# A change to a kernel

A Trainium2 kernel in Tile. Each change is traced through the code before it is run; then its result is given, and at the end why.

## The inputs

From the reference program:

~~~python
kernel_name = 'mk_gps_d2_gnn_r16_b4cb25'
~~~

The reference program's inputs, by name, type and shape:

~~~text
x: float32 [6250, 256]
src: int32 [106250]
dst: int32 [106250]
L0_gnn_W: float32 [256, 8, 32]
L0_gnn_att_src: float32 [8, 32]
L0_gnn_att_dst: float32 [8, 32]
L0_gnn_bias: float32 [256]
L0_mix_Wqkv: float32 [768, 256]
L0_mix_ln1_g: float32 [256]
L0_mix_ln1_b: float32 [256]
L0_mix_W1: float32 [256, 256]
L0_mix_b1: float32 [256]
L0_mix_W2: float32 [256, 256]
L0_mix_b2: float32 [256]
L0_mix_ln2_g: float32 [256]
L0_mix_ln2_b: float32 [256]
L0_ffn_router_w: float32 [8, 256]
L0_ffn_w1: float32 [8, 256, 256]
L0_ffn_b1: float32 [8, 256]
L0_ffn_w2: float32 [8, 256, 256]
L0_ffn_b2: float32 [8, 256]
L1_gnn_W1: float32 [4, 64, 256]
L1_gnn_a1: float32 [4, 128]
L1_gnn_W2: float32 [256, 256]
L1_gnn_a2: float32 [512]
L1_mix_W_qkv: float32 [256, 768]
L1_mix_b_qkv: float32 [768]
L1_mix_W_out: float32 [256, 256]
L1_mix_b_out: float32 [256]
L1_ffn_W1: float32 [256, 1024]
L1_ffn_b1: float32 [1024]
L1_ffn_Wg: float32 [1024, 8]
L1_ffn_bg: float32 [8]
L1_ffn_Wd: float32 [8, 1024, 256]
L1_ffn_bd: float32 [8, 256]
~~~

## The kernel

This version passes the check below. Parts that the changes do not touch are left out, as marked.

~~~python
import math
from contextlib import ExitStack
import concourse.bass as bass
import concourse.tile as tile
from concourse import mybir
from concourse._compat import with_exitstack
from concourse.masks import make_identity
F32 = mybir.dt.float32
F32R = mybir.dt.float32r
BF = mybir.dt.bfloat16
I32 = mybir.dt.int32
AF = mybir.ActivationFunctionType
# ... lines 13 to 16 left out
P = 128
N = 6250
D = 256
# ... lines 20 to 25 left out
NH = NT // NPC
CAP = NT * P
TW = 264
MT = 7 * P
EC = 831
CM = 2
CW = CM * P
SC0 = [16, 14, 10, 6, 3]
SC = [20, 16, 13]
SCM = max(SC0 + SC)
TM = max(2 * max(SC0), max(SC)) + 7
# ... lines 37 to 40 left out
    return bass.AP(tensor=ap.tensor, offset=ap.offset + offset, ap=[list(d) for d in dims])
# ... lines 42 to 44 left out
    def add(self, gen, first=False):
# ... lines 46 to 67 left out
def gps_kernel(ctx, tc, I, out, dbg=None):
    nc = tc.nc
    V, S_, G, TE, SP = nc.vector, nc.scalar, nc.gpsimd, nc.tensor, nc.sync
    dram = ctx.enter_context(tc.tile_pool(name="dram", bufs=1, space=DRAM))
    const = ctx.enter_context(tc.tile_pool(name="const", bufs=1))
    ps = ctx.enter_context(tc.tile_pool(name="ps", bufs=1, space=PSUM))
    def bank(tag):
        return ps.tile([P, 512], F32, tag=tag, bufs={"agg": 2, "at": 2, "sm": 1, "mm": 3}[tag], name=tag)
    ident = const.tile([P, P], F32, name="ident")
    make_identity(nc, ident)
# ... lines 78 to 110 left out
    table0 = dram.tile([2 * NP, TW], F32, name="table0")
    table1 = dram.tile([2 * NP, TW], F32, name="table1")
# ... lines 113 to 115 left out
    xn0 = [dram.tile([n * P, D], F32, name=f"xn0_{i}") for i, n in enumerate(SC0)]
    yb0 = [dram.tile([(2 * n + 7) * P, D], F32, name=f"yb0_{i}") for i, n in enumerate(SC0)]
# ... lines 118 to 120 left out
    ybuf = [dram.tile([(n + 7) * P, D], F32, name=f"ybuf_{i}") for i, n in enumerate(SC)]
    sp = ctx.enter_context(tc.tile_pool(name="sp", bufs=2))
    def cut(sizes):
        starts = [sum(sizes[:i]) for i in range(len(sizes))]
        return starts, [(b0 + i, min(CM, n - i)) for b0, n in zip(starts, sizes) for i in range(0, n, CM)]
# ... lines 126 to 130 left out
    def split(hi, lo, src):
        S_.activation(hi, src, AF.Copy)
        V.tensor_sub(lo, src, hi.bitcast(F32))
    def mm3(o, ah, al, bh, bl, start, stop):
        TE.matmul(o, ah, bh, start=start, stop=False)
        TE.matmul(o, ah, bl, start=False, stop=False)
        TE.matmul(o, al, bh, start=False, stop=stop)
    def stats(mv, x, n):
        st = sp.tile([P, CM, 6], F32, tag="bnst", bufs=2, name="bnst")
# ... lines 140 to 142 left out
    def rstd_of(r, nm, mv):
        S_.activation(r, mv[:, :, 1], AF.Sqrt, bias=eps5[:])
        V.reciprocal(r, r)
        V.scalar_tensor_tensor(nm, mv[:, :, 0], -1.0, r, op0=ALU.mult, op1=ALU.mult)
    def normed(o, x, r, nm, n):
        for j in range(n):
            S_.activation(o[:, j, :], x[:, j, :], AF.Identity, bias=nm[:, j:j + 1], scale=r[:, j:j + 1])
    def layernorm(o, x, n):
        mv = sp.tile([P, CM, 2], F32, tag="mv", bufs=2, name="mv")
        r = sp.tile([P, 2, CM], F32, tag="rstd", bufs=3, name="rstd")
        stats(mv, x, n)
        rstd_of(r[:, 0, :n], r[:, 1, :n], mv[:, :n])
        normed(o, x, r[:, 0], r[:, 1], n)
    def bcast_row(pool, name, src, width, q=None):
        t = pool.tile([P, width], F32, tag=name, name=name)
        (q or SP).dma_start(t[:], ap_of(src, 0, [[0, P], [1, width]]))
        return t
    def col_vec(pool, name, src, k):
        t = pool.tile([P, k], F32, tag=name, name=name)
        SP.dma_start(t[:], src.rearrange("(k p) -> p k", p=P))
        return t
    def kd(ap):
        return ap.rearrange("(k p) n -> p k n", p=P)
    def load_kd(pool, name, src, n, tag=None):
        t = pool.tile([P, 2, n], F32, tag=tag or name, name=name)
        SP.dma_start(t[:], kd(src))
        return t
    def split_w(pool, name, t, n):
        hi = pool.tile([P, 2, n], F32R, tag=name + "h", bufs=1, name=name + "h")
        lo = pool.tile([P, 2, n], F32R, tag=name + "l", bufs=1, name=name + "l")
        split(hi[:], lo[:], t)
        return hi, lo
    def fold(pool, dst, w, att, H):
        for k in range(2):
# ... lines 177 to 191 stand in the diff
    def load_nodes(t, src, b0, n):
        if b0 + n == NB and src is I["x"]:
            V.memset(t[:, n - 1, :], 0.0)
            SP.dma_start(t[:BL, n - 1, :], src[(NB - 1) * P:N, :])
            n -= 1
        if n:
            SP.dma_start(t[:, :n], rows_of(src, b0, n))
    def bc(v, n):
        return v[:, None, :].to_broadcast([P, n, D])
    def top(pl, n, masks, ws):
        sh = [P, n, 8]
        def t_(tag, w=8):
            return sp.tile([P, CM, w], F32, tag=tag, bufs=2, name=tag)[:, :n, :]
        l = t_("lg")
        m = t_("lm1", 1)
        V.tensor_reduce(out=m, in_=pl, axis=AX.X, op=ALU.max)
        V.tensor_tensor(out=l, in0=pl, in1=m.to_broadcast(sh), op=ALU.subtract)
        S_.activation(l, l, AF.Exp)
        s = t_("ls", 1)
        V.tensor_reduce(out=s, in_=l, axis=AX.X, op=ALU.add)
        V.reciprocal(s, s)
        V.tensor_tensor(out=l, in0=l, in1=s.to_broadcast(sh), op=ALU.mult)
# ... lines 214 to 224 left out
    def route(dp, masks, nb, stride):
        K = len(masks)
        T = K * nb + 7
# ... lines 228 to 235 left out
        pt_ = pw_[:, 256:]
        TE.matmul(pw_[:, :nb * 8], tri[:], mf, start=True, stop=True)
        TE.matmul(pt_[:, :nb * 8], onesb[:], mf, start=True, stop=True)
        tot = t_("tot", [P, 8, SCM])
        V.tensor_copy(tot[:, :, :nb], pt_[:, :nb * 8].rearrange("p (b e) -> p e b", e=8))
# ... lines 241 to 256 left out
        V.tensor_tensor(out=inc[:], in0=inc[:], in1=st[:, :, None].to_broadcast([P, 8, SCM]), op=ALU.add)
        V.tensor_tensor(out=inc[:, :, :nb], in0=inc[:, :, :nb],
                        in1=pw_[:, :nb * 8].rearrange("p (b e) -> p e b", e=8), op=ALU.add)
# ... lines 260 to 272 left out
        V.tensor_tensor(out=te[:, :T], in0=ntile[:, :T, None].to_broadcast([P, T, 7]),
                        in1=end[:, None, :7].to_broadcast([P, T, 7]), op=ALU.is_ge)
        tf = t_("tf", [P, TM])
        V.tensor_reduce(out=tf[:, :T], in_=te[:, :T], axis=AX.X, op=ALU.add)
        ti = t_("ti", [P, TM], I32, 2)
        V.tensor_scalar(ti[:, :T], tf[:, :T], float(stride), None, op0=ALU.mult)
        sel = t_("sel", [8, TM], F32R, 2)
        V.tensor_scalar(sel[:, :T], tf[:8, :T], iota_col[:8, 0:1], None, op0=ALU.is_equal)
        yield 3.0
        pp_ = bank("sm")
        for j in range(nb):
            for i in range(K):
# ... lines 285 to 287 left out
                V.tensor_scalar(kt[:, :T], ntile[:, :T], kf[:, i, j:j + 1], iota_col[:, 0:1],
                                op0=ALU.is_equal, op1=ALU.mult)
                V.tensor_scalar(kt[:, T:2 * T], ntile[:, :T], kf[:, i, j:j + 1], float(j),
                                op0=ALU.is_equal, op1=ALU.mult)
                TE.matmul(pp_[:, :2 * T], oh[:], kt[:, :2 * T],
# ... lines 293 to 296 left out
        node = t_("node", [P, TM], I32, 2)
# ... lines 298 to 300 left out
    def split8(pool, tw, name, src):
        t = tw.tile([8, D], F32, tag="b8", name="b8")
        SP.dma_start(t[:], src)
        hi = pool.tile([8, D], F32R, name=name + "h")
        lo = pool.tile([8, D], F32R, name=name + "l")
        split(hi[:], lo[:], t[:])
        return hi, lo
    def add_bias(o, sel, g, b):
        s_ = sel[:, g:g + 1].to_broadcast([8, P])
        TE.matmul(o, s_, b[0][:], start=False, stop=False)
        TE.matmul(o, s_, b[1][:], start=False, stop=True)
    def gathered(o, src, ix):
        G.indirect_dma_start(out=o, out_offset=None, in_=src, in_offset=bass.IndirectOffsetOnAxis(ap=ix, axis=0))
    src_p, dst_p = I["src"], I["dst"]
    def edge_ranges(pp):
# ... lines 316 to 348 left out
        V.tensor_reduce(out=cnt[:], in_=drf[:], axis=AX.X, op=ALU.add)
        ptr = pp.tile([P, 1], F32, name="ptr")
        V.scalar_tensor_tensor(ptr[:], q[:], float(EC), cnt[:], op0=ALU.mult, op1=ALU.add)
        pt_ = bank("sm")
# ... lines 353 to 357 left out
        pb = bank("sm")
# ... lines 359 to 407 left out
    GB = 7
    def edge_flags(pp, srcr, dsth, g):
# ... lines 410 to 413 left out
        node = pp.tile([P, GB], F32, tag="node", bufs=2, name="node")
# ... lines 415 to 417 left out
        V.tensor_tensor(out=srcx[:, bs, :], in0=srcr[:, bs, :], in1=kp.to_broadcast([P, GB, NT]), op=ALU.mult)
        x_ = pp.tile([P, GB], F32, tag="x_", bufs=2, name="x_")
        V.scalar_tensor_tensor(x_[:], ov[:], float(NP), on[:], op0=ALU.mult, op1=ALU.add)
        V.tensor_tensor(out=srcx[:, bs, 0], in0=srcx[:, bs, 0], in1=x_[:], op=ALU.add)
        df = pp.tile([P, GB, NT + 2], F32, tag="df", bufs=1, name="df")
        V.tensor_tensor(out=df[:], in0=dsth[:, bs, :], in1=kp.to_broadcast([P, GB, NT + 2]), op=ALU.mult)
        V.tensor_tensor(out=df[:], in0=df[:], in1=ov[:, :, None].to_broadcast([P, GB, NT + 2]), op=ALU.subtract)
# ... lines 425 to 484 left out
        V.tensor_reduce(out=ad, in_=pad[:, :NT * 3 * H].rearrange("p (t k h) -> p h t k", t=NT, k=3),
                        axis=AX.X, op=ALU.add)
        return ad, rmt
    def gat_scores(b, H, slope, rows, pre):
# ... lines 489 to 491 left out
        for h in range(NPC):
            hs = slice(h * NH, (h + 1) * NH)
            V.tensor_tensor(out=e[:, :, hs], in0=rows[h][:, :, D:D + H].rearrange("p t h -> p h t"),
                            in1=ad[:, :, hs], op=ALU.add)
        V.scalar_tensor_tensor(e, e, slope, e, op0=ALU.mult, op1=ALU.max)
# ... lines 497 to 510 left out
        V.tensor_tensor_scan(f2, rf2, e2, NEG, op0=ALU.add, op1=ALU.max)
# ... lines 512 to 522 left out
        pb = pc[:, 2 * P:2 * P + 2 * H]
        V.tensor_tensor(out=f, in0=f, in1=bk, op=ALU.max)
        V.tensor_tensor(out=bk, in0=fm[:, b:b + 1, :].to_broadcast(sh),
                        in1=pb[:, 0:H, None].to_broadcast(sh), op=ALU.add)
        V.tensor_tensor(out=f, in0=f, in1=bk, op=ALU.max)
        V.tensor_tensor(out=bk, in0=lm[:, b:b + 1, :].to_broadcast(sh),
                        in1=pb[:, H:2 * H, None].to_broadcast(sh), op=ALU.add)
        V.tensor_tensor(out=f, in0=f, in1=bk, op=ALU.max)
# ... lines 531 to 540 left out
    def gat_piece(b, h, H, r, pe, pa):
        w = D + H if H > 1 else 258
        hs = slice(h * NH, (h + 1) * NH)
        s = gp.tile([P, NH, P], F32, tag="s", bufs=3, name="s")
        V.tensor_tensor(out=s[:], in0=iota_bf[:, None, :].to_broadcast([P, NH, P]),
                        in1=rel[:, b, hs, None].to_broadcast([P, NH, P]), op=ALU.is_equal)
# ... lines 547 to 563 left out
    def overfull(table, adp, H, slope, den):
        with tc.tile_pool(name="ov", bufs=1) as op:
# ... lines 566 to 571 left out
            with tc.For_i(0, n, 1) as i:
# ... lines 573 to 589 left out
                pt_ = bank("sm")
# ... lines 591 to 630 left out
                o, r = t_("oo", TW), t_("or", H)
# ... lines 632 to 636 left out
                SP.dma_start(table[bass.ds(rn + NP, P), :], o[:])
# ... lines 638 to 641 left out
    def attention(table, adp, H, slope, done, filler, budget):
        rows = {b: gat_gather(table, b) for b in range(AHEAD)}
        pes = {0: gat_exp(0, H, slope, rows[0], gat_pre(adp, 0, H))}
        for b in range(NB):
# ... lines 646 to 652 left out
            pe = pes.pop(b)
            r = rows.pop(b)
# ... lines 655 to 667 left out
    wt = pro.tile([P, 2, 272], F32, tag="wld", bufs=1, name="wt")
    S_.dma_start(wt[:, :, :D], kd(I["L0_gnn_W"]))
    fold(pro, wt[:, :, 256:264], wt, bcast_row(pro, "att_s", I["L0_gnn_att_src"], D, S_), 8)
    fold(pro, wt[:, :, 264:272], wt, bcast_row(pro, "att_d", I["L0_gnn_att_dst"], D, S_), 8)
    w0h, w0l = split_w(pro, "w0", wt[:], 272)
    kvh = pro.tile([P, 2, 512], F32R, name="kvh")
    kvl = pro.tile([P, 2, 512], F32R, name="kvl")
    for i in range(2):
        cs = slice(i * D, (i + 1) * D)
        wt = pro.tile([P, 2, 272], F32, tag="wld", bufs=1, name="wkv")
        S_.dma_start(wt[:, :, :D], kd(I["L0_mix_WkvT"])[:, :, cs])
        split(kvh[:, :, cs], kvl[:, :, cs], wt[:, :, :D])
# ... lines 680 to 688 left out
    for ci in range(NC):
        b0, n = chunks[ci]
        normed(xs[:, b0:b0 + n], xs[:, b0:b0 + n], rs0[:, b0:b0 + n], nm0[:, b0:b0 + n], n)
        xh, xl = transp(pro, "pxt", xs[:, b0:b0 + n], n, 2)
        for j in range(n):
            b = b0 + j
            js = slice(j * P, (j + 1) * P)
            kr = BL if b == NB - 1 else P
            ph = bank("mm")
            for k in range(2):
                mm3(ph[:, :272], xh[:, k, js], xl[:, k, js], w0h[:, k, :], w0l[:, k, :], k == 0, k == 1)
            ht = pro.tile([P, 264], F32, tag="ht", bufs=2, name="ht")
            S_.activation(ht[:], ph[:, :264], AF.Copy)
            put_ad(adp0, b, ph, 264, 8)
            SP.dma_start(table0[b * P:(b + 1) * P, :], ht[:])
            pk = bank("mm")
            for k in range(2):
                mm3(pk[:, :512], xh[:, k, js], xl[:, k, js], kvh[:, k, :], kvl[:, k, :], k == 0, k == 1)
            ex = pro.tile([P, D], F32, tag="ex", bufs=2, name="ex")
            S_.activation(ex[:], pk[:, :D], AF.Exp)
            ke = pro.tile([P, D], F32, tag="ke", bufs=2, name="ke")
            V.tensor_scalar(ke[:], pk[:, :D], 0.0, None, op0=ALU.max)
            V.scalar_tensor_tensor(ke[:], ex[:], 1.0, ke[:], op0=ALU.min, op1=ALU.add)
            ve = ves[b % 2]
            S_.activation(ve[:, :, :P], pk[:, D:].rearrange("p (c n) -> p c n", c=2), AF.Copy)
# ... lines 714 to 720 left out
    for c in range(2):
        for h in range(4):
            r_ = slice(h * 32, (h + 1) * 32)
# ... lines 724 to 726 left out
    pro_cm.__exit__(None, None, None)
    overfull(table0, adp0, 8, 0.2, den0)
    with tc.tile_pool(name="w0", bufs=1, reuse_waits="tile") as wp, \
# ... lines 730 to 742 stand in the diff
        rt = load_kd(wp, "rt", I["L0_ffn_rT"], 8)
        w1e = wp.tile([P, 8, 2, D], F32, name="w1e")
        w2e = wp.tile([P, 8, 2, D], F32, name="w2e")
        for e in range(8):
            SP.dma_start(w1e[:, e], kd(I["L0_ffn_w1"][e]))
            SP.dma_start(w2e[:, e], kd(I["L0_ffn_w2"][e]))
        w1f = w1e[:].rearrange("p e k n -> p (e k n)")
# ... lines 750 to 760 stand in the diff
        accs = {}
        def mix0(ci):
            b0, n = chunks[ci]
            nt = n * P
            x = dp.tile([P, CM, D], F32, tag="cx", bufs=3, name="cx")
            accs[ci] = x
# ... lines 767 to 785 stand in the diff
                for c in range(2):
                    TE.matmul(pt_[:, c * 132:(c + 1) * 132], qt[:, c, j * P:(j + 1) * P], kvbd[:, c, :],
                              start=True, stop=True)
                pv = pt_[:, :264].rearrange("p (c n) -> p c n", c=2)
# ... lines 790 to 792 left out
                V.tensor_tensor(out=u[:, j, :].rearrange("p (c h d) -> p c h d", c=2, h=4),
                                in0=pv[:, :, :P].rearrange("p c (h d) -> p c h d", h=4),
                                in1=z[:, :, :, None].to_broadcast([P, 2, 4, 32]), op=ALU.mult)
# ... lines 796 to 825 stand in the diff
            j = b - chunks[ci][0]
            rd = sp.tile([P, 8], F32, tag="rd", bufs=2, name="rd")
            V.tensor_scalar(rd[:], pa[:, D:D + 8], 1e-16, None, op0=ALU.add)
# ... lines 829 to 843 left out
        def gate0(ci):
            acc = accs.pop(ci)
            b0, n = chunks[ci]
            nt = n * P
            s = at(sc00, b0)
            c0 = b0 - sc00[s]
            xn = dp.tile([P, CM, D], F32, tag="cxn", name="cxn2")
            layernorm(xn, acc, n)
# ... lines 852 to 863 stand in the diff
                for k in range(2):
                    TE.matmul(pl[:, j * 8:(j + 1) * 8], xT[:, k, j * P:(j + 1) * P], rt[:, k, :],
                              start=(k == 0), stop=(k == 1))
# ... lines 867 to 870 left out
            tot = sp.tile([P, CM, 1], F32, tag="ltot", bufs=2, name="ltot")
# ... lines 872 to 876 left out
            yield 1.0 * n
        def experts0(s):
            nb, bb = SC0[s], sc00[s]
# ... lines 880 to 920 stand in the diff
                acc = dp.tile([P, CM, D], F32, tag="cr", bufs=2, name="cr")
                SP.dma_start(acc[:, :n], rows_of(xr0, b0, n))
                for j in range(n):
                    for i in range(2):
                        yg = dp.tile([P, D], F32, tag="yg", bufs=3, name="yg")
                        gathered(yg[:], yb0[s][:], sli[:, i, b0 + j - bb:b0 + j - bb + 1])
                        V.scalar_tensor_tensor(acc[:, j, :], yg[:], pw[:, b0 + j, i:i + 1], acc[:, j, :],
                                               op0=ALU.mult, op1=ALU.add)
                SP.dma_start(rows_of(xmid, b0, n), acc[:, :n])
                mv = mv0[:, b0:b0 + n, :]
                stats(mv, acc, n)
                rstd_of(rs0[:, b0:b0 + n], nm0[:, b0:b0 + n], mv)
# ... lines 933 to 945 stand in the diff
                    SP.dma_start(table1[(b0 + j) * P:(b0 + j + 1) * P, :], ht[:])
                    yield .7 if j < n - 1 else -.7
        fl.add(mix0(0))
# ... lines 949 to 954 left out
    with tc.tile_pool(name="w1", bufs=1, reuse_waits="tile") as wp, \
            tc.tile_pool(name="g1", bufs=1, reuse_waits="tile") as gp:
        tw_cm = tc.tile_pool(name="tw1", bufs=2, reuse_waits="tile")
        tw = tw_cm.__enter__()
        wt = tw.tile([P, 2, 272], F32, tag="wld", bufs=1, name="wt2")
        SP.dma_start(wt[:, :, :D], kd(I["L1_gnn_W2T"]))
        fold(tw, wt[:, :, 256:257], wt, bcast_row(tw, "att_s1", I["L1_gnn_a2"][0:D], D), 1)
        fold(tw, wt[:, :, 257:258], wt, bcast_row(tw, "att_d1", I["L1_gnn_a2"][D:2 * D], D), 1)
        z2h, z2l = split_w(wp, "z2", wt[:, :, :258], 258)
        wq = tw.tile([P, 2, 3 * D], F32, bufs=1, name="wq1")
        SP.dma_start(wq[:], kd(I["L1_mix_W_qkv"]))
        wo = load_kd(wp, "wo", I["L1_mix_W_out"], D)
        mean = tw.tile([P, 4], F32, bufs=1, name="mean")
        for i in range(2):
            for k in range(2):
                c = 2 * i + k
                ws = wq[:, k, i * D:(i + 1) * D]
# ... lines 972 to 974 left out
        kv1h, kv1l = split_w(wp, "kv1", wq[:, :, D:], 512)
        q1h, q1l = split_w(wp, "q1", wq[:, :, :D], D)
        bk = bcast_row(wp, "bk1", I["L1_mix_b_qkv"][D:2 * D], D)
        mb = tw.tile([P, 2], F32, bufs=1, name="mb")
        V.tensor_reduce(out=mb[:, 0:1], in_=bk[:], axis=AX.X, op=ALU.add)
        V.tensor_scalar(mb[:, 0:1], mb[:, 0:1], 1.0 / D, None, op0=ALU.mult)
        V.tensor_scalar(bk[:], bk[:], mb[:, 0:1], None, op0=ALU.subtract)
        bq_r = bcast_row(tw, "bq_r", I["L1_mix_b_qkv"][0:D], D)
        V.tensor_reduce(out=mb[:, 1:2], in_=bq_r[:], axis=AX.X, op=ALU.add)
        V.tensor_scalar(mb[:, 1:2], mb[:, 1:2], 1.0 / D, None, op0=ALU.mult)
        bq = col_vec(wp, "bq1", I["L1_mix_b_qkv"][0:D], 2)
        V.tensor_scalar(bq[:], bq[:], mb[:, 1:2], None, op0=ALU.subtract)
        bv_r = bcast_row(wp, "bv_r", I["L1_mix_b_qkv"][2 * D:], D)
        bv_c = col_vec(tw, "bv_c", I["L1_mix_b_qkv"][2 * D:], 2)
        wvT = tw.tile([P, 2, D], F32, bufs=1, name="wvT")
        for k in range(2):
            pt_ = bank("mm")
            for c in range(2):
                TE.transpose(pt_[:, c * P:(c + 1) * P], wq[:, c, 2 * D + k * P:2 * D + (k + 1) * P], ident[:])
            S_.activation(wvT[:, k, :], pt_[:, :D], AF.Copy)
        wvo = tw.tile([P, 2, D], F32, bufs=1, name="wvo")
        for m in range(2):
            po = bank("mm")
            for k in range(2):
                TE.matmul(po[:, :D], wvT[:, k, m * P:(m + 1) * P], wo[:, k, :], start=(k == 0), stop=(k == 1))
            S_.activation(wvo[:, m, :], po[:, :D], AF.Copy)
        voh, vol = split_w(wp, "vo", wvo[:], D)
        bo = bcast_row(wp, "bo1", I["L1_mix_b_out"], D)
        po = bank("mm")
        for k in range(2):
            TE.matmul(po[:, :D], bv_c[:, k:k + 1].to_broadcast([P, P]), wo[:, k, :], start=(k == 0), stop=(k == 1))
        V.tensor_add(bo[:], bo[:], po[:, :D])
        tw_cm.__exit__(None, None, None)
        dp_cm = tc.tile_pool(name="d1", bufs=2, reuse_waits="tile")
        dp = dp_cm.__enter__()
        csq = wp.tile([P, 2], F32, name="csq")
        V.memset(csq[:], 0.0)
        kvs = wp.tile([P, 2, 258], F32, name="kvs")
        kvo = wp.tile([P, 2, 257], F32, name="kvo")
        def xnorm1(ci):
            b0, n = chunks[ci]
            x = dp.tile([P, CM, D], F32, tag="cx", bufs=2, name="cx1")
            SP.dma_start(x[:, :n], rows_of(xmid, b0, n))
            xn = dp.tile([P, CM, D], F32, tag="cxn", bufs=1, name="cxn1")
            normed(xn, x, rs0[:, b0:b0 + n], nm0[:, b0:b0 + n], n)
            return x, transp(dp, "xt", xn, n)
        def kv1():
            pkv = [bank("mm") for _ in range(2)]
            for ci in range(NC):
                b0, n = chunks[ci]
                x, (xh, xl) = xnorm1(ci)
                yield .25 * n
                k4 = []
                f4 = []
                for j in range(n):
                    kr = BL if b0 + j == NB - 1 else P
                    js = slice(j * P, (j + 1) * P)
                    pk = bank("mm")
                    for k in range(2):
                        mm3(pk[:, :512], xh[:, k, js], xl[:, k, js], kv1h[:, k, :], kv1l[:, k, :], k == 0, k == 1)
# ... lines 1035 to 1037 left out
                    f = sp.tile([P, 2], F32, tag="f1", bufs=2 * CM, name="f1")
                    S_.activation(k2[:], kc[:], AF.Square, accum_out=f[:, 0:1])
# ... lines 1040 to 1043 left out
                    S_.activation(ve[:, :D], pk[:, D:], AF.Copy, scale=f[:, 0:1])
                    V.tensor_copy(ve[:, D:D + 1], f[:, 0:1])
                    k2s = dp.tile([P, D], F32, tag="k2s", bufs=2 * CM, name="k2s")
                    S_.activation(k2s[:], k2[:], AF.Square)
# ... lines 1048 to 1052 left out
                    yield 2.2
# ... lines 1054 to 1060 left out
                yield .4 * n
# ... lines 1062 to 1070 left out
            for k in range(2):
                pt_ = bank("mm")
                for c in range(2):
                    TE.transpose(pt_[:, c * P:(c + 1) * P], kvs[:, c, k * P:(k + 1) * P], ident[:])
                S_.activation(kvT[:, k, :], pt_[:, :D], AF.Copy)
            V.memset(kvo[:, :, D:D + 1], 1.0)
            for m in range(2):
                po = bank("mm")
                for k in range(2):
                    TE.matmul(po[:, :D], kvT[:, k, m * P:(m + 1) * P], wo[:, k, :], start=(k == 0), stop=(k == 1))
                S_.activation(kvo[:, m, :D], po[:, :D], AF.Copy)
            yield 4.
        def mix1(ci):
            b0, n = chunks[ci]
            nt = n * P
            x, (xh, xl) = xnorm1(ci)
# ... lines 1087 to 1100 stand in the diff
                    TE.matmul(pn[:, j:j + 1], qq[:, m, j * P:(j + 1) * P], ones[:, 0:1], start=(m == 0), stop=(m == 1))
            nrm = sp.tile([P, CM], F32, tag="nrm", bufs=2, name="nrm")
            S_.activation(nrm[:, :n], pn[:, :n], AF.Sqrt)
            V.tensor_add(x[:, :n], x[:, :n], bc(bo, n))
            yield .4 * n
            for j in range(n):
                js = slice(j * P, (j + 1) * P)
                pt_ = bank("mm")
                for k in range(2):
                    TE.matmul(pt_[:, :257], q2[:, k, js], kvo[:, k, :], start=(k == 0), stop=(k == 1))
                f = sp.tile([P, 2], F32, tag="f2", bufs=2, name="f2")
                V.tensor_scalar(f[:, 0:1], pt_[:, D:D + 1], 1e-7, None, op0=ALU.add)
                V.reciprocal(f[:, 0:1], f[:, 0:1])
                V.tensor_scalar(f[:, 1:2], f[:, 0:1], nrm[:, j:j + 1], 1e-12, op0=ALU.mult, op1=ALU.max)
# ... lines 1115 to 1125 stand in the diff
            V.tensor_scalar(rd[:, :4], pa[:, D:D + 4], 1e-30, None, op0=ALU.max)
            V.reciprocal(rd[:, :4], rd[:, :4])
            t = dp.tile([P, 1, D], F32, tag="gt", bufs=2, name="gt1")
            V.tensor_tensor(out=t[:, 0, :].rearrange("p (h d) -> p h d", h=4),
                            in0=pa[:, :D].rearrange("p (h d) -> p h d", h=4),
                            in1=rd[:, :4, None].to_broadcast([P, 4, 64]), op=ALU.mult)
            ex = dp.tile([P, 1, D], F32, tag="gx", bufs=2, name="gx1")
            S_.activation(ex[:], t[:], AF.Exp)
            V.tensor_scalar(t[:], t[:], 0.0, -1.0, op0=ALU.max, op1=ALU.add)
            V.scalar_tensor_tensor(t[:], ex[:], 1.0, t[:], op0=ALU.min, op1=ALU.add)
# ... lines 1136 to 1142 stand in the diff
            put_ad(adp2, b, pz, 257, 1)
            SP.dma_start(table0[b * P:(b + 1) * P, :], zt[:])
        fl.add(kv1())
        for ci in range(NC):
# ... lines 1147 to 1152 left out
    with tc.tile_pool(name="w2", bufs=1, reuse_waits="tile") as wp, \
            tc.tile_pool(name="g2", bufs=1, reuse_waits="tile") as gp:
        dp_cm = tc.tile_pool(name="d2", bufs=1, reuse_waits="tile")
        dp = dp_cm.__enter__()
        f1h = wp.tile([P, 2, 1024], F32R, name="f1h")
        f1l = wp.tile([P, 2, 1024], F32R, name="f1l")
        for q_ in range(4):
            t = dp.tile([P, 2, D], F32, tag="hf", name="fwl")
            SP.dma_start(t[:], kd(I["L1_ffn_W1"])[:, :, q_ * D:(q_ + 1) * D])
            split(f1h[:, :, q_ * D:(q_ + 1) * D], f1l[:, :, q_ * D:(q_ + 1) * D], t[:])
        fb1 = col_vec(wp, "fb1", I["L1_ffn_b1"], 8)
        wg = wp.tile([P, 8, 8], F32, name="wg")
        SP.dma_start(wg[:], kd(I["L1_ffn_Wg"]))
        bg = bcast_row(wp, "bg", I["L1_ffn_bg"], 8)
        bd = split8(wp, dp, "bd", I["L1_ffn_bd"])
        wd = wp.tile([P, 8, 8, D], F32, name="wd")
        for e in range(8):
            SP.dma_start(wd[:, e], kd(I["L1_ffn_Wd"][e]))
        wdf = wd[:].rearrange("p e k n -> p (e k n)")
        accs = {}
        masks = {}
        def acc2(ci):
            b0, n = chunks2[ci]
            accs[ci] = dp.tile([P, CM, D], F32, tag="cx", bufs=3, name="cx2")
            SP.dma_start(accs[ci][:, :n], rows_of(xmix, b0, n))
        def gat2_done(b, pa):
# ... lines 1179 to 1187 left out
            if j == chunks2[ci][1] - 1:
                fl.add(gate(ci), True)
                s = at(sc0, b)
                if b == sc0[s] + SC[s] - 1:
# ... lines 1192 to 1202 stand in the diff
            b0, n = chunks2[ci]
            nt = n * P
            xn = dp.tile([P, CM, D], F32, tag="cxn", bufs=1, name="cxnf")
            layernorm(xn, acc, n)
            s = at(sc0, b0)
            c0 = b0 - sc0[s]
            SP.dma_start(rows_of(xn3[s], c0, n), xn[:, :n])
            SP.dma_start(rows_of(xres, b0, n), acc[:, :n])
            xh, xl = transp(dp, "xt", xn, n)
            yield .25 * n
            h = dp.tile([P, 8, CW], F32, tag="hf", name="hf")
            yield from hidden(h, xh, xl, nt)
# ... lines 1215 to 1219 left out
            lg = sp.tile([P, CM, 8], F32, tag="lgt", bufs=2, name="lgt")
# ... lines 1221 to 1225 left out
            yield 2.0 * n
        def experts(s):
            nb, bb = SC[s], sc0[s]
            T, sli, node, ti, sel = yield from route(dp, [masks.pop(s)], nb, 8 * D)
            xgs = {}
            def fetch(g):
                xgs[g] = dp.tile([P, CM, D], F32, tag="xg", bufs=2, name="xg")
                for i in range(min(CM, T - g)):
                    gathered(xgs[g][:, i, :], xn3[s][:], node[:, g + i:g + i + 1])
            fetch(0)
            yield 3.
            for g in range(0, T, CM):
                if g + CM < T:
                    fetch(g + CM)
                n = min(CM, T - g)
                xh, xl = transp(dp, "xt", xgs.pop(g), n)
# ... lines 1242 to 1258 stand in the diff
                gathered(yg[:], ybuf[s][:], sli[:, 0, j:j + 1])
                xr = dp.tile([P, D], F32, tag="xr", bufs=2, name="xr")
                SP.dma_start(xr[:], xres[b * P:(b + 1) * P, :])
# ... lines 1262 to 1264 left out
                yield -.5
# ... lines 1266 to 1269 left out
def layout(a):
# ... lines 1271 to 1273 left out
    o = {k: a[k] for k in (
        "x", "L0_gnn_bias", "L0_mix_b1", "L0_mix_b2", "L0_mix_ln1_g", "L0_mix_ln1_b", "L0_mix_ln2_g", "L0_mix_ln2_b",
# ... lines 1276 to 1283 left out
    o["L0_mix_WqT"] = a["L0_mix_Wqkv"][:D].T
    o["L0_mix_WkvT"] = a["L0_mix_Wqkv"][D:].T
    o["L0_mix_W1T"] = a["L0_mix_W1"].T
    o["L0_mix_W2T"] = a["L0_mix_W2"].T
    o["L0_ffn_rT"] = a["L0_ffn_router_w"].T
    o["L1_gnn_W1T"] = a["L1_gnn_W1"].reshape(D, D).T
    o["L1_gnn_a1s"] = a["L1_gnn_a1"][:, :64].reshape(D)
    o["L1_gnn_a1d"] = a["L1_gnn_a1"][:, 64:].reshape(D)
    o["L1_gnn_W2T"] = a["L1_gnn_W2"].T
# ... lines 1293 to 1307 left out
~~~

## The check

Each version is built for the chip and then run in the instruction-level simulator with its race detector on. The run must end, and the outputs must be finite and agree with the reference within bounds. A version can fail by a data race, a semaphore race, a deadlock, NaN or inf, wrong values, a read of memory that it has not written, or a refusal by the build. The simulator fills memory that was never written with NaN and refuses most reads of bytes that still belong to an earlier tile. Tile gives a tile its slot at its first write; tiles of one tag take their slots in the order in which the code first writes them, while other ready work may be reordered; a deadlock over slots is found when the kernel is built.

## Change 1, to the kernel above

~~~diff
--- before.py
+++ after.py
@@ -177,15 +177,20 @@
             pr = pool.tile([P, D], F32, tag="fold", name="fold")
             V.tensor_tensor(out=pr[:], in0=w[:, k, :D], in1=att[:], op=ALU.mult)
             V.tensor_reduce(out=dst[:, k, :], in_=pr[:].rearrange("p (h d) -> p h d", h=H), axis=AX.X, op=ALU.add)
-    def transp(pool, name, xt, n, bufs=1, w=None):
-        w = w or (CW if n > 1 else P)
-        hi = pool.tile([P, 2, w], F32R, tag=name + "h", bufs=bufs, name=name + "h")
-        lo = pool.tile([P, 2, w], F32R, tag=name + "l", bufs=bufs, name=name + "l")
+    def turn(xt, n):
+        pt_ = bank("mm")
         for k in range(2):
-            pt_ = bank("mm")
             for j in range(n):
-                TE.transpose(pt_[:, j * P:(j + 1) * P], xt[:, j, k * P:(k + 1) * P], ident[:])
-            split(hi[:, k, :n * P], lo[:, k, :n * P], pt_[:, :n * P])
+                TE.transpose(pt_[:, (k * n + j) * P:(k * n + j + 1) * P], xt[:, j, k * P:(k + 1) * P], ident[:])
+        return pt_[:, :2 * n * P].rearrange("p (k m) -> p k m", k=2)
+    def turned(pool, tag, xt, n, bufs=1):
+        o = pool.tile([P, 2, CW], F32, tag=tag, bufs=bufs, name=tag)
+        S_.activation(o[:, :, :n * P], turn(xt, n), AF.Copy)
+        return o
+    def transp(pool, name, xt, n, bufs=1):
+        hi = pool.tile([P, 2, CW], F32R, tag=name + "h", bufs=bufs, name=name + "h")
+        lo = pool.tile([P, 2, CW], F32R, tag=name + "l", bufs=bufs, name=name + "l")
+        split(hi[:, :, :n * P], lo[:, :, :n * P], turn(xt, n))
         return hi, lo
     def rows_of(ap, b0, n):
         return ap[b0 * P:(b0 + n) * P, :].rearrange("(j p) f -> p j f", p=P)
@@ -730,13 +735,19 @@
             tc.tile_pool(name="g0", bufs=1, reuse_waits="tile") as gp:
         tw_cm = tc.tile_pool(name="tw0", bufs=2, reuse_waits="tile")
         tw = tw_cm.__enter__()
-        qh, ql = split_w(wp, "q", load_kd(tw, "wq", I["L0_mix_WqT"], D, "wld")[:], D)
-        m1h, m1l = split_w(wp, "m1", load_kd(tw, "wm1", I["L0_mix_W1T"], D, "wld")[:], D)
+        wq = load_kd(wp, "wq", I["L0_mix_WqT"], D)
+        m1 = load_kd(wp, "wm1", I["L0_mix_W1T"], D)
         m2 = load_kd(wp, "wm2", I["L0_mix_W2T"], D)
         b1m = col_vec(wp, "b1m", I["L0_mix_b1"], 2)
-        b2m = bcast_row(wp, "b2m", I["L0_mix_b2"], D)
-        g1 = bcast_row(wp, "g1", I["L0_mix_ln1_g"], D)
-        be1 = bcast_row(wp, "be1", I["L0_mix_ln1_b"], D)
+        b2m = col_vec(wp, "b2m", I["L0_mix_b2"], 2)
+        g1 = col_vec(wp, "g1", I["L0_mix_ln1_g"], 2)
+        be1 = col_vec(wp, "be1", I["L0_mix_ln1_b"], 2)
+        V.tensor_add(be1[:], be1[:], b2m[:])
+        pb = bank("mm")
+        for m in range(2):
+            for k in range(2):
+                TE.matmul(pb[:, m:m + 1], m1[:, k, m * P:(m + 1) * P], b2m[:, k:k + 1], start=(k == 0), stop=(k == 1))
+        V.tensor_sub(b1m[:], b1m[:], pb[:, :2])
         g2 = bcast_row(wp, "g2", I["L0_mix_ln2_g"], D)
         be2 = bcast_row(wp, "be2", I["L0_mix_ln2_b"], D)
         gb = bcast_row(wp, "gb", I["L0_gnn_bias"], D)
@@ -750,11 +761,10 @@
         w2f = w2e[:].rearrange("p e k n -> p (e k n)")
         b1e = split8(wp, tw, "b1e", I["L0_ffn_b1"])
         b2e = split8(wp, tw, "b2e", I["L0_ffn_b2"])
-        wt = tw.tile([P, 2, 272], F32, tag="wld1", bufs=1, name="wt1")
-        SP.dma_start(wt[:, :, :D], kd(I["L1_gnn_W1T"]))
-        fold(tw, wt[:, :, 256:260], wt, bcast_row(tw, "att_s", I["L1_gnn_a1s"], D), 4)
-        fold(tw, wt[:, :, 260:264], wt, bcast_row(tw, "att_d", I["L1_gnn_a1d"], D), 4)
-        z1h, z1l = split_w(wp, "z1", wt[:, :, :264], 264)
+        z1 = wp.tile([P, 2, TW], F32, name="z1")
+        SP.dma_start(z1[:, :, :D], kd(I["L1_gnn_W1T"]))
+        fold(tw, z1[:, :, 256:260], z1, bcast_row(tw, "att_s", I["L1_gnn_a1s"], D), 4)
+        fold(tw, z1[:, :, 260:264], z1, bcast_row(tw, "att_d", I["L1_gnn_a1d"], D), 4)
         tw_cm.__exit__(None, None, None)
         dp_cm = tc.tile_pool(name="d0", bufs=1, reuse_waits="tile")
         dp = dp_cm.__enter__()
@@ -767,19 +777,20 @@
             load_nodes(x, I["x"], b0, n)
             xn = dp.tile([P, CM, D], F32, tag="cxn", name="cxn")
             normed(xn, x, rs0[:, b0:b0 + n], nm0[:, b0:b0 + n], n)
-            xh, xl = transp(dp, "xt", xn, n)
+            xT = turned(dp, "xT", xn, n)
             yield .25 * n
+            pq_ = bank("mm")
+            for m in range(2):
+                for k in range(2):
+                    TE.matmul(pq_[:, m * nt:(m + 1) * nt], wq[:, k, m * P:(m + 1) * P], xT[:, k, :nt],
+                              start=(k == 0), stop=(k == 1))
+            pq_ = pq_[:, :2 * nt].rearrange("p (m n) -> p m n", m=2)
+            ex = dp.tile([P, 2, CW], F32, tag="hm", name="exq")[:, :, :nt]
             qt = dp.tile([P, 2, CW], F32, tag="qt", name="qt")
-            for m in range(2):
-                pq_ = bank("mm")
-                for k in range(2):
-                    mm3(pq_[:, :nt], qh[:, k, m * P:(m + 1) * P], ql[:, k, m * P:(m + 1) * P],
-                        xh[:, k, :nt], xl[:, k, :nt], k == 0, k == 1)
-                ex = dp.tile([P, CW], F32, tag="he", bufs=2, name="exq")
-                S_.activation(ex[:, :nt], pq_[:, :nt], AF.Exp)
-                S_.activation(qt[:, m, :nt], pq_[:, :nt], AF.Relu)
-                V.scalar_tensor_tensor(qt[:, m, :nt], ex[:, :nt], 1.0, qt[:, m, :nt], op0=ALU.min, op1=ALU.add)
-                yield .33 * n
+            S_.activation(ex, pq_, AF.Exp)
+            S_.activation(qt[:, :, :nt], pq_, AF.Relu)
+            V.scalar_tensor_tensor(qt[:, :, :nt], ex, 1.0, qt[:, :, :nt], op0=ALU.min, op1=ALU.add)
+            yield .9 * n
             u = dp.tile([P, CM, D], F32, tag="u", name="u")
             for j in range(n):
                 pt_ = bank("mm")
@@ -796,30 +807,32 @@
                 yield .5
             V.tensor_add(u[:, :n], u[:, :n], xn[:, :n])
             layernorm(u, u, n)
-            V.tensor_mul(u[:, :n], u[:, :n], bc(g1, n))
-            V.tensor_add(u[:, :n], u[:, :n], bc(be1, n))
-            xh, xl = transp(dp, "xt", u, n)
+            x1 = dp.tile([P, 2, CW], F32, tag="xT", name="x1")
+            pt_ = turn(u, n)
+            for k in range(2):
+                S_.activation(x1[:, k, :nt], pt_[:, k, :], AF.Identity, scale=g1[:, k:k + 1], bias=be1[:, k:k + 1])
             yield .25 * n
-            hm = dp.tile([P, 2, CW], F32, tag="qt", name="hm")
+            ph_ = bank("mm")
+            hm = dp.tile([P, 2, CW], F32, tag="hm", name="hm")
             for m in range(2):
-                ph_ = bank("mm")
                 for k in range(2):
-                    mm3(ph_[:, :nt], m1h[:, k, m * P:(m + 1) * P], m1l[:, k, m * P:(m + 1) * P],
-                        xh[:, k, :nt], xl[:, k, :nt], k == 0, k == 1)
-                S_.activation(hm[:, m, :nt], ph_[:, :nt], AF.Gelu, bias=b1m[:, m:m + 1])
-                yield .33 * n
-            V.tensor_add(u[:, :n], u[:, :n], bc(b2m, n))
+                    TE.matmul(ph_[:, m * nt:(m + 1) * nt], m1[:, k, m * P:(m + 1) * P], x1[:, k, :nt],
+                              start=(k == 0), stop=(k == 1))
+                S_.activation(hm[:, m, :nt], ph_[:, m * nt:(m + 1) * nt], AF.Gelu, bias=b1m[:, m:m + 1])
+            yield .9 * n
+            py = bank("mm")
             for j in range(n):
-                py = bank("mm")
+                js = slice(j * P, (j + 1) * P)
                 for k in range(2):
-                    TE.matmul(py[:, :D], hm[:, k, j * P:(j + 1) * P], m2[:, k, :], start=(k == 0), stop=(k == 1))
-                V.tensor_add(u[:, j, :], u[:, j, :], py[:, :D])
-                yield .9
-            layernorm(u, u, n)
+                    TE.matmul(py[:, j * D:(j + 1) * D], hm[:, k, js], m2[:, k, :], start=(k == 0), stop=False)
+                for k in range(2):
+                    TE.matmul(py[:, j * D + k * P:j * D + (k + 1) * P], x1[:, k, js], ident[:],
+                              start=False, stop=(k == 1))
+            layernorm(u, py[:, :n * D].rearrange("p (j f) -> p j f", j=n), n)
             V.tensor_mul(u[:, :n], u[:, :n], bc(g2, n))
-            V.tensor_add(u[:, :n], u[:, :n], bc(be2, n))
+            V.tensor_add(x[:, :n], x[:, :n], bc(be2, n))
             V.tensor_add(x[:, :n], x[:, :n], u[:, :n])
-            yield 0.1
+            yield 1.3 * n
         def gat0_done(b, pa):
             ci = at([c[0] for c in chunks], b)
             acc = accs[ci]
@@ -852,12 +865,7 @@
             SP.dma_start(rows_of(xn0[s], c0, n), xn[:, :n])
             V.tensor_add(acc[:, :n], acc[:, :n], xn[:, :n])
             SP.dma_start(rows_of(xr0, b0, n), acc[:, :n])
-            xT = dp.tile([P, 2, CW], F32, tag="u", name="xTg")
-            for k in range(2):
-                pt_ = bank("mm")
-                for j in range(n):
-                    TE.transpose(pt_[:, j * P:(j + 1) * P], xn[:, j, k * P:(k + 1) * P], ident[:])
-                S_.activation(xT[:, k, :nt], pt_[:, :nt], AF.Copy)
+            xT = turned(dp, "xT", xn, n)
             yield .25 * n
             pl = bank("sm")
             for j in range(n):
@@ -880,41 +888,40 @@
             T, sli, node, ti, sel = yield from route(dp, masks.pop(s), nb, 2 * D)
             xg, hs = {}, {}
             def fetch(g):
-                xg[g] = dp.tile([P, D], F32, tag="xg", bufs=3, name="xg")
-                gathered(xg[g][:], xn0[s][:], node[:, g:g + 1])
-            def turned(t, tag):
-                pt_ = bank("mm")
-                for k in range(2):
-                    TE.transpose(pt_[:, k * P:(k + 1) * P], t[:, k * P:(k + 1) * P], ident[:])
-                o = dp.tile([P, 2, P], F32, tag=tag, bufs=2, name=tag)
-                S_.activation(o[:].rearrange("p k n -> p (k n)"), pt_[:, :D], AF.Copy)
-                return o
+                if g >= T:
+                    return
+                xg[g] = dp.tile([P, CM, D], F32, tag="xg", bufs=2, name="xg")
+                for i in range(min(CM, T - g)):
+                    gathered(xg[g][:, i, :], xn0[s][:], node[:, g + i:g + i + 1])
             def layer(t, w, r, b, g):
                 po = bank("mm")
-                for k in range(2):
-                    TE.matmul(po[:, :D], t[:, k, :], w[:, bass.ds(r + k * D, D)], start=(k == 0), stop=False)
-                add_bias(po[:, :D], sel, g, b)
-                return po
-            for g in range(2):
-                fetch(g)
+                for i in range(len(r)):
+                    o = po[:, i * D:(i + 1) * D]
+                    for k in range(2):
+                        TE.matmul(o, t[:, k, i * P:(i + 1) * P], w[:, bass.ds(r[i] + k * D, D)],
+                                  start=(k == 0), stop=False)
+                    add_bias(o, sel, g + i, b)
+                return po[:, :len(r) * D].rearrange("p (i f) -> p i f", f=D)
+            fetch(0)
             yield 3.0
-            for g in range(T + 1):
-                if g + 2 < T:
-                    fetch(g + 2)
+            for g in range(0, T + CM, CM):
+                fetch(g + CM)
                 if g < T:
-                    xT = turned(xg.pop(g), "xT")
-                    r = TE.value_load(ti[0:1, g:g + 1], min_val=0, max_val=7 * 2 * D)
+                    n = min(CM, T - g)
+                    xT = turned(dp, "exT", xg.pop(g), n)
+                    r = [TE.value_load(ti[0:1, g + i:g + i + 1], min_val=0, max_val=7 * 2 * D) for i in range(n)]
                     ph = layer(xT, w1f, r, b1e, g)
-                    h = dp.tile([P, D], F32, tag="eh", bufs=2, name="eh")
-                    S_.activation(h[:], ph[:, :D], AF.Gelu)
+                    h = dp.tile([P, CM, D], F32, tag="eh", bufs=2, name="eh")
+                    S_.activation(h[:, :n], ph, AF.Gelu)
                     hs[g] = h, r
                 if g:
-                    h, r = hs.pop(g - 1)
-                    py = layer(turned(h, "hT"), w2f, r, b2e, g - 1)
-                    y = dp.tile([P, D], F32, tag="ey", bufs=2, name="ey")
-                    S_.activation(y[:], py[:, :D], AF.Copy)
-                    SP.dma_start(yb0[s][(g - 1) * P:g * P, :], y[:])
-                yield -2.6
+                    h, r = hs.pop(g - CM)
+                    n = len(r)
+                    py = layer(turned(dp, "hT", h, n), w2f, r, b2e, g - CM)
+                    y = dp.tile([P, CM, D], F32, tag="ey", bufs=2, name="ey")
+                    S_.activation(y[:, :n], py, AF.Copy)
+                    SP.dma_start(rows_of(yb0[s], g - CM, n), y[:, :n])
+                yield -2.6 * CM
             for b0, n in chunks:
                 if not bb <= b0 < bb + nb:
                     continue
@@ -933,13 +940,12 @@
                 xn = dp.tile([P, CM, D], F32, tag="cxn", name="cxn3")
                 normed(xn, acc, rs0[:, b0:b0 + n], nm0[:, b0:b0 + n], n)
                 yield .5 * n
-                xh, xl = transp(dp, "xt", xn, n)
+                xT = turned(dp, "xT", xn, n)
                 yield .25 * n
                 for j in range(n):
                     ph = bank("mm")
                     for k in range(2):
-                        js = slice(j * P, (j + 1) * P)
-                        mm3(ph[:, :264], xh[:, k, js], xl[:, k, js], z1h[:, k, :], z1l[:, k, :], k == 0, k == 1)
+                        TE.matmul(ph[:, :TW], xT[:, k, j * P:(j + 1) * P], z1[:, k, :], start=(k == 0), stop=(k == 1))
                     ht = dp.tile([P, TW], F32, tag="ht", bufs=2, name="ht1")
                     S_.activation(ht[:], ph[:, :TW], AF.Copy)
                     put_ad(adp1, b0 + j, ph, 260, 4)
@@ -1087,14 +1093,15 @@
             yield .25 * n
             q2 = dp.tile([P, 2, CW], F32, tag="q2", bufs=1, name="q2")
             qq = dp.tile([P, 2, CW], F32, tag="qq", bufs=1, name="qq")
+            pq_ = bank("mm")
             for m in range(2):
-                pq_ = bank("mm")
                 ms = slice(m * P, (m + 1) * P)
                 for k in range(2):
-                    mm3(pq_[:, :nt], q1h[:, k, ms], q1l[:, k, ms], xh[:, k, :nt], xl[:, k, :nt], k == 0, k == 1)
-                S_.activation(q2[:, m, :nt], pq_[:, :nt], AF.Square, bias=bq[:, m:m + 1])
-                S_.activation(qq[:, m, :nt], q2[:, m, :nt], AF.Square)
-                yield .33 * n
+                    mm3(pq_[:, m * nt:(m + 1) * nt], q1h[:, k, ms], q1l[:, k, ms], xh[:, k, :nt], xl[:, k, :nt],
+                        k == 0, k == 1)
+                S_.activation(q2[:, m, :nt], pq_[:, m * nt:(m + 1) * nt], AF.Square, bias=bq[:, m:m + 1])
+            S_.activation(qq[:, :, :nt], q2[:, :, :nt], AF.Square)
+            yield .7 * n
             pn = bank("sm")
             for j in range(n):
                 for m in range(2):
@@ -1115,11 +1122,15 @@
                 V.reciprocal(f[:, 1:2], f[:, 1:2])
                 V.tensor_mul(f[:, 1:2], f[:, 1:2], f[:, 0:1])
                 V.scalar_tensor_tensor(x[:, j, :], pt_[:, :D], f[:, 1:2], x[:, j, :], op0=ALU.mult, op1=ALU.add)
-                po_ = bank("mm")
+                yield .7
+            po_ = bank("mm")
+            for j in range(n):
+                js = slice(j * P, (j + 1) * P)
                 for k in range(2):
-                    mm3(po_[:, :D], xh[:, k, js], xl[:, k, js], voh[:, k, :], vol[:, k, :], k == 0, k == 1)
-                V.tensor_add(x[:, j, :], x[:, j, :], po_[:, :D])
-                yield 1.6
+                    mm3(po_[:, j * D:(j + 1) * D], xh[:, k, js], xl[:, k, js], voh[:, k, :], vol[:, k, :],
+                        k == 0, k == 1)
+            V.tensor_add(x[:, :n], x[:, :n], po_[:, :n * D].rearrange("p (j f) -> p j f", j=n))
+            yield .9 * n
             SP.dma_start(rows_of(xmix, b0, n), x[:, :n])
         def gat1_done(b, pa):
             rd = sp.tile([P, 8], F32, tag="rd", bufs=2, name="rd1")
@@ -1136,7 +1147,7 @@
             xh, xl = transp(dp, "zt", t, 1, 2)
             pz = bank("mm")
             for k in range(2):
-                mm3(pz[:, :258], xh[:, k, :], xl[:, k, :], z2h[:, k, :], z2l[:, k, :], k == 0, k == 1)
+                mm3(pz[:, :258], xh[:, k, :P], xl[:, k, :P], z2h[:, k, :], z2l[:, k, :], k == 0, k == 1)
             zt = dp.tile([P, TW], F32, tag="zrow", bufs=2, name="zrow")
             S_.activation(zt[:, :257], pz[:, :257], AF.Copy)
             V.memset(zt[:, 257:], 1.0)
@@ -1192,11 +1203,13 @@
                     fl.add(experts(s))
         def hidden(h, xh, xl, nt):
             for m in range(8):
-                ph_ = bank("mm")
+                i = m % 2 * nt
+                if i == 0:
+                    ph_ = bank("mm")
                 ms = slice(m * P, (m + 1) * P)
                 for k in range(2):
-                    mm3(ph_[:, :nt], f1h[:, k, ms], f1l[:, k, ms], xh[:, k, :nt], xl[:, k, :nt], k == 0, k == 1)
-                S_.activation(h[:, m, :nt], ph_[:, :nt], AF.Gelu, bias=fb1[:, m:m + 1])
+                    mm3(ph_[:, i:i + nt], f1h[:, k, ms], f1l[:, k, ms], xh[:, k, :nt], xl[:, k, :nt], k == 0, k == 1)
+                S_.activation(h[:, m, :nt], ph_[:, i:i + nt], AF.Gelu, bias=fb1[:, m:m + 1])
                 yield .33 * nt / P
         def gate(ci):
             acc = accs.pop(ci)
@@ -1242,17 +1255,19 @@
                 yield .25 * n
                 h = dp.tile([P, 8, CW], F32, tag="hf", name="hx")
                 yield from hidden(h, xh, xl, n * P)
+                py = bank("mm")
                 for i in range(n):
                     r = TE.value_load(ti[0:1, g + i:g + i + 1], min_val=0, max_val=7 * 8 * D)
-                    py = bank("mm")
+                    o = py[:, i * D:(i + 1) * D]
                     for k in range(8):
-                        TE.matmul(py[:, :D], h[:, k, i * P:(i + 1) * P], wdf[:, bass.ds(r + k * D, D)],
+                        TE.matmul(o, h[:, k, i * P:(i + 1) * P], wdf[:, bass.ds(r + k * D, D)],
                                   start=(k == 0), stop=False)
-                    add_bias(py[:, :D], sel, g + i, bd)
-                    yt = dp.tile([P, D], F32, tag="yt", bufs=2, name="yt")
-                    S_.activation(yt[:], py[:, :D], AF.Copy)
-                    SP.dma_start(ybuf[s][(g + i) * P:(g + i + 1) * P, :], yt[:])
-                    yield 3.6 if i < n - 1 else -3.6
+                    add_bias(o, sel, g + i, bd)
+                    yield 3.8
+                yt = dp.tile([P, CM, D], F32, tag="yt", bufs=1, name="yt")
+                S_.activation(yt[:, :n], py[:, :n * D].rearrange("p (i f) -> p i f", f=D), AF.Copy)
+                SP.dma_start(rows_of(ybuf[s], g, n), yt[:, :n])
+                yield -.1
             for j in range(nb):
                 b = bb + j
                 yg = dp.tile([P, D], F32, tag="yg", bufs=2, name="yg")
~~~

### Trace

1. Inventory.
- `transp` loses `w`. New `turn` puts both k halves in one "mm" bank, and new `turned` copies that to an F32 tile [P,2,CW].
- w0 setup: `wq`, `m1` and `z1` become plain F32; `b2m`, `g1`, `be1` become column vectors; `be1` is adjusted by adding `b2m`, and `b1m` through bank `pb`.
- `mix0`: one bank each for Q, hidden and output; tags "xT", "hm", "qt"; the residual goes through `ident`.
- `gate0` and the table1 projection use `turned`.
- `experts0` works in pairs: "xg", "exT", "eh", "hT", "ey".
- `mix1`: shared `pq_` and `po_`. `gat1_done`: `:P`. `hidden`: two m per bank. `experts`: one `py` and one `yt` per pair.

2. Does `turn` index within a bank? For n=2, (k*n+j)*P gives 0, 128, 256, 384, ending at 512 fp32, which is 2 KiB exactly. For n=1 it gives 0 and 128. The view `pt_[:, :2*n*P]` as [P,2,n*P] puts k at stride nP and j inside it, so `xT[:, k, j*P:(j+1)*P]` is node block j, feature half k. Right for both n. `split` gets matching 3-D shapes, and its VectorE subtract has one PSUM input only.

3. Does any caller depend on the old narrow width? The n=1 caller printed is `gat1_done`, and it now slices `xh[:, k, :P]`, so the unwritten upper half is not read. Others slice `:nt` or `js`. Tag "zt" grows from 1 to 2 KiB per tile over four slots, 4 KiB in d1. The total of d1, g1 and w1 cannot be formed from the printed lines.

4. The bias folding. Before, the MLP input was v = LN*g1+be1 and the residual was v+b2. Now `be1` holds be1+b2, so x1 = v+b2. `pb[:, m]` sums `m1[:, k, m-slice]`.T times `b2m[:, k]`, which is W1·b2 for output half m, and `b1m` loses it. Then W1·x1 + b1m = W1·v + b1, as before. The add into `be1` leaves `b2m` intact for the matmul. `pb` columns 0 and 1 run as two closed groups in turn; the second start clears bits only, not data, as the Trainium skill's PSUM page says.

5. Per-partition g1 after the transpose: features are on partitions, `g1[:, k:k+1]` is from `"(k p) -> p k"`, matching feature k*128+p. `AF.Identity` with scale and bias gives g1*LN+be1. Legal for ScalarE from PSUM into SBUF.

6. Residual through `ident`: lhsT = `x1[:, k, js]` is [feature, node], times identity gives [node, feature], written to columns j*256+k*128. At j=0, k=0 of the MLP starts over columns 0..255, k=1 adds, then two identity matmuls add to 0..127 and 128..255 with bits set. At j=1 the start clears bits over the bank, but nothing adds to 0..255 again. All TensorE, in order.

7. Is there an oddity in stop? The piece at columns 0..127 ends with `stop=(k == 1)` false, so its last write has no stop; only 128..255 gets one. The skill's PSUM page says last_mm has no observable effect and a synchronised mid-group read is allowed. The values come out right; whether a builder check looks at stop per column is not shown. It stays a small doubt.

8. `layernorm(u, py view, n)`: `stats` (partly left out) and `normed` index `x[:, j, :]`, which an AP [P,n,D] supports. `normed` reads PSUM on ScalarE, output SBUF. The old `u` is overwritten after the transposes read it, a dependence Tile tracks. Final: x + be2 + LN*g2 equals the old sum.

9. Q in `mix0`: m*nt+nt reaches 512 at most. `exq` and `hm` share tag "hm", bufs 1: `exq` is last read by the `scalar_tensor_tensor`, before the `hm` write. `x1` follows `xT` in tag "xT"; `xT` is last read by the Q matmuls, well before. No cycle there. Could `gate0` cut in between? Its "xT" copy needs its "cxn" tile, which waits for `mix0`'s `xn`, last read at `V.tensor_add(u, u, xn)`, before `x1` is written. So, by the tags "cxn" and "xT" alone, even the order xT(mix), xT(gate), x1 drains.

10. Bank holding over yields. In `mix0`, `mix1` and `experts0`, every new "mm" tile is read out before the next yield. In `hidden`, `ph_` lives across one yield, and in `experts` `py` lives across the 3.8 yields. Three "mm" slots exist; the held tile's remaining writes need only `h`, already written, `wdf`, `ti` and `sel`. None waits on another generator's bank, so ready work releases it. The filler's code is left out.

11. `hidden` indices: m=0 gives i=0, a new bank; m=1 gives i=nt; m=2 gives i=0 again, through m=7. At nt=256 the last slice is 256..511. ScalarE reading half 0 while TensorE writes half 1 is the same bank × quadrant; both touch one tile, and Tile serialises same-bank pairs of engines within a tensor. The same holds for `ph_` in `mix0` and `pq_` in `mix1`. The start at half 1 follows the close of half 0.

12. `experts0` by hand, nb=16: T=39. `fetch(0)` takes tiles 0,1. g=0: fetch(2), `hs[0]`. g=2: fetch(4) reuses the slot popped at 0, `hs[2]` stored, `hs[0]` popped; rows 0..1 written. g=20 is alike. g=38: fetch(40) returns, n=1, `hs[38]` has one `r`; then `hs[36]`. g=40: fetch returns, `g < T` false, pops 38 and writes row tile 38, the last of (2*16+7). T is odd for every SC0 entry, so range(0, T+2, 2) always ends at T+1. "eh" needs two live tiles, and has bufs=2.

13. In `layer`, i=1 at columns 256..511 starts after `add_bias` closed i=0; `sel[:, g+i]` matches, `g - CM` is passed for the second layer. Four registers from `value_load` may be live instead of two; no limit is printed.

14. `z1`: DMA fills 0..255, folds fill 256..263, so all TW columns are written before the matmul. `fold` reads `:D` and writes beyond it. The F32 matmuls replacing mm3 do not lose precision against the split form.

15. Space in w0: weights fall by roughly 6 KiB for q, m1 and z1 and 3 KiB for broadcast rows; d0 grows by about 3 KiB. It shrinks overall.

16. `mix1`: `x` already holds bias and kernel term when `po_` is added over [P,n,D], before the store. `qq` reads both halves of `q2` after both were written. `experts`: g stepping 2, `yt` slice `:n`, `rows_of(ybuf[s], g, n)` stays within nb+7 tiles; one `yt` slot of 2 KiB equals the two old ones of 1 KiB.

17. Weighing. No certain fault. Remaining doubts: the unclosed stop in step 7, the 4 KiB in d1, and the left-out filler. The riskiest new access is the read of `py` in the second `layernorm`; it is closed by the identity matmuls accumulating over columns whose bits the `start=(k == 0)` matmul set. The forecast is a pass.

Verdict before the run: it passes the check (chance of passing: 80 in 100).

### Result

The version passed the check.

## Why change 1 passed

A near version was refused by the build:

~~~text
ValueError: Not enough space for pool "d2" with 38.09375 kb per partition, max_allocated=0 in MemoryType.SB. There was 36.21875 kb per partition left
  Pool allocated at kernel.py:1167
  line 1320, in kernel: gps_kernel(tc, args, {"out": out})
~~~

From that version to this one:

~~~diff
--- before.py
+++ after.py
@@ -1265,5 +1265,5 @@
                     add_bias(o, sel, g + i, bd)
                     yield 3.8
-                yt = dp.tile([P, CM, D], F32, tag="yt", bufs=2, name="yt")
+                yt = dp.tile([P, CM, D], F32, tag="yt", bufs=1, name="yt")
                 S_.activation(yt[:, :n], py[:, :n * D].rearrange("p (i f) -> p i f", f=D), AF.Copy)
                 SP.dma_start(rows_of(ybuf[s], g, n), yt[:, :n])
~~~

The place most easily broken is space in pool `d2`. The change widens `yt` from `[P, D]` to `[P, CM, D]`, that is from 1 KiB to 2 * 256 * 4 = 2048 bytes per partition.

The near version kept `bufs=2`, so `yt` took 4 KiB. The build refused it: `d2` needed 38.09375 KiB and 36.21875 KiB was left, 1.875 KiB too much. The two versions differ only in this count. With `bufs=1` one 2 KiB slot goes, the pool needs 36.09375 KiB, and 0.125 KiB (128 bytes) remains. `yt` then takes the 2 KiB that two slots of 1 KiB took before. The rule, that a pool must fit in what is left per partition, comes from the message.

One slot is enough for correctness: the next pair's `S_.activation(yt[:, :n], ...)` must wait until the store of the previous pair has read the slot, and that store waits on nothing later.

The new shared banks hold too. The column groups in `py` run one after another, so, by the Trainium skill's PSUM page, a later start clears bits of finished groups and leaves their data.

On a chip. No chip run of this version is shown, and a pass in the simulator leaves that open.

The trace in hindsight. Step 16 decided it: "one `yt` slot of 2 KiB equals the two old ones of 1 KiB", which recounts correctly. Step 17 did not carry this forward and named the `layernorm` read of `py` as the riskiest access; `d2` had the thin margin, 128 bytes.

Step 10 is false in "need only `h`, already written, `wdf`, `ti` and `sel`" for the held `ph_` of `hidden`, whose second half needs `f1h`, `f1l`, `xh` and `xl`; these are written too. For `py` of `experts` the list leaves out `bd`, which `add_bias` reads and which is written at setup.

Step 3 is inexact in "The n=1 caller printed is `gat1_done`": `experts` also calls `transp` with n=1, for example at g=26 when T=27. It does no harm, since `hidden` is passed `n * P` and slices to it.

Step 14's precision claim was a guess; the pass shows only that the bounds hold. Steps 8, 10 and 13 leaned on left-out lines or an unprinted limit. The result settles, for build and simulator, the `stop` doubt, the 4 KiB in `d1`, the registers and the filler.

To carry over. When a change batches several outputs into one wider tile, multiply the new tile bytes by `bufs` and compare with the old product for that pool; here keeping both slots overran `d2` and dropping one left 128 bytes.
